# A change to a kernel

A Trainium2 kernel in raw Bass. Each change is traced through the code before it is run; then its result is given, and at the end why.

## The inputs

The reference program's inputs, by name, type and shape:

~~~text
L0_attn_hidden_states: float32 [8, 512, 128]
L0_attn_norm_w: float32 [128]
L0_attn_in_proj_w: float32 [128, 5152]
L0_attn_conv_w: float32 [3072, 4]
L0_attn_conv_b: float32 [3072]
L0_attn_dt_bias: float32 [32]
L0_attn_A_log: float32 [32]
L0_attn_D: float32 [32]
L0_attn_gate_norm_w: float32 [2048]
L0_attn_out_proj_w: float32 [2048, 128]
L0_ffn_ln1_g: float32 [128]
L0_ffn_ln1_b: float32 [128]
L0_ffn_w1: float32 [512, 128]
L0_ffn_b1: float32 [512]
L0_ffn_ln2_g: float32 [512]
L0_ffn_ln2_b: float32 [512]
L0_ffn_w2: float32 [128, 512]
L0_ffn_b2: float32 [128]
~~~

## The kernel

This version passes the check below. Parts that the changes do not touch are left out, as marked.

~~~python
from contextlib import ExitStack
import numpy as np
import concourse.bass as bass
from concourse import mybir
F32 = mybir.dt.float32
F32R = mybir.dt.float32r
BF16 = mybir.dt.bfloat16
ALU = mybir.AluOpType
ACT = mybir.ActivationFunctionType
AX_X = mybir.AxisListType.X
P = 128
NB, S, DM = 8, 512, 128
H, HP, G, NS, KW = 32, 64, 8, 64, 4
DI = H * HP
CH = S // P
NCH = NB * CH
UNITS, R = G // 2, 4
SLOTS = UNITS * R
TILES = 10
CONVS = 6
# ... lines 21 to 24 left out
Z0, X0, B0, C0, DT0 = 0, DI, 2 * DI, 2 * DI + G * NS, 2 * DI + 2 * G * NS
DPROJ = DT0 + H
# ... lines 27 to 95 left out
def build(nc, hid_in, norm_w, in_w, conv_w, conv_b, dt_bias, a_log, d_skip, gnorm_w, out_w,
          ln1_g, ln1_b, w1, b1, ln2_g, ln2_b, w2, b2, out):
    ctx = ExitStack()
    with ctx:
# ... lines 100 to 103 left out
        def sem(name):
            return ctx.enter_context(nc.semaphore(name))
        ident4 = sb("ident4", [P, S])
        ident = ident4[:, 0:P]
        sel = sb("sel", [96, SLOTS, 2 * P], BF16)
# ... lines 109 to 113 left out
        w_out = sb("w_out", [P, SLOTS, DM])
        nw = sb("nw", [P, 1])
        cw = sb("cw", [P, UNITS, CONVS, KW])
        cb_bias = sb("cb_bias", [P, UNITS, CONVS])
        dskip = sb("dskip", [P, SLOTS])
        gnw = sb("gnw", [P, SLOTS])
        dtb = sb("dtb", [P, H])
        alog = sb("alog", [P, H])
        aexp = sb("aexp", [P, 2, H])
# ... lines 123 to 131 left out
        dt_all = sb("dt_all", [P, NCH, H])
        da_parts = sb("da_parts", [96, NB * S], BF16)
        pr_parts = sb("pr_parts", [96, NB * S], BF16)
# ... lines 135 to 143 left out
        chan = sb("chan", [P, 2 * CONVS - 1, S])
# ... lines 145 to 161 left out
        def chan_of(q, t):
            return 0 if t == 0 else 1 + (CONVS - 1) * (q % 2) + t - 1
# ... lines 164 to 172 left out
        raw_w2 = gated[:, :, :, :].rearrange("p a b s -> p (a b s)")[:, 2048:2048 + DPROJ - 4096]
        work = chan[:, :, :].rearrange("p a s -> p (a s)")
        gflat = gated[:, :, :, :].rearrange("p a b s -> p (a b s)")
        gate_flat, cdec_flat = (t.rearrange("p a s -> p (a s)") for t in (gate[:, :, :], cdec[:, :, :]))
        quarter = [gate_flat[:, 0:1024], gate_flat[:, 1024:2048], cdec_flat[:, 0:1024], cdec_flat[:, 1024:2048]]
        xg = [t.rearrange("p (c d) -> p c d", d=DM) for t in quarter]
        wk = [t.rearrange("p a s -> p (a s)") for t in (xdt[:, 0:2, :], xdt[:, 2:4, :], ssum[:, :, :], cbs[:, :, :])] + [gflat[:, 0:1024]]
        stat = gflat[:, 1024:2048]
        bn_in = stat[:, 0:6 * NCH].rearrange("p (c k) -> p c k", k=6)
        mv_in = stat[:, 192:192 + 2 * NCH].rearrange("p (c k) -> p c k", k=2)
        mean, var = mv_in[:, :, 0], mv_in[:, :, 1]
        var_eps, root, newton, r1, r2, r12, res_scale, res_bias = (stat[:, 256 + 32 * i:288 + 32 * i] for i in range(8))
        ones_p = stat[:, 512:640]
        da3 = work[:, 4096:5632].bitcast(BF16).rearrange("p (k b i) -> p k b i", k=3, b=NB)
        pr3 = raw_w[:, 2048:3584].bitcast(BF16).rearrange("p (k b i) -> p k b i", k=3, b=NB)
        xn_cm = (sq, rbs)
        w_dt = raw_w2[:, DT0 - 4096:DT0 - 4096 + H]
        prod = raw_w[:, 1024:2048]
        zeros = bt[:, 0, :]
        da_cols, pr_cols = (t[:, :].rearrange("p (c b i) -> p c b i", c=CH, b=NB) for t in (da_parts, pr_parts))
        w_loaded = [sem(f"w_loaded_{q}") for q in range(UNITS)]
        aux_loaded = sem("aux_loaded")
        w2_loaded = sem("w2_loaded")
        wo_loaded = sem("wo_loaded")
        small_loaded = sem("small_loaded")
        x_loaded = [sem(f"x_loaded_{i}") for i in range(4)]
        consts = sem("consts")
        ident_done = sem("ident_done")
# ... lines 201 to 206 stand in the diff
        in_stats = sem("in_stats")
        in_aggr = sem("in_aggr")
        rstep_v = sem("rstep_v")
        rstep_a = sem("rstep_a")
        xn_done = sem("xn_done")
        xn_t = sem("xn_t")
        xn_copied = sem("xn_copied")
        resid = sem("resid")
        w_norm = sem("w_norm")
        whi = sem("whi")
        wlo = sem("wlo")
        raw_parts = sem("raw_parts")
        raw_parts_v = sem("raw_parts_v")
        da_part = sem("da_part")
        da_rest = sem("da_rest")
        da_third = sem("da_third")
        pr_part = sem("pr_part")
        pr_rest = sem("pr_rest")
        pr_third = sem("pr_third")
        da_moved = sem("da_moved")
        pr_moved = sem("pr_moved")
        dt_mm = sem("dt_mm")
        dt_raw = sem("dt_raw")
        dtstep_v = sem("dtstep_v")
        dtstep_a = sem("dtstep_a")
        pr_t = sem("pr_t")
        wo_scaled = sem("wo_scaled")
# ... lines 234 to 350 left out
        def squares(i, half):
            return result_bank(i, half)[:, 2 * WCOL:2 * WCOL + 4].rearrange("p (c k) -> p c k", k=2)[:, :, 0:1]
        def reach(eng, s, value):
            if value > 0:
                eng.wait_ge(s, value)
        def item(i):
            return 0 <= i < NB
        def tile_sources(q):
            found = []
            bsrc = raw_w2[:, P * q:P * q + P]
            csrc = raw_w2[:, G * NS + P * q:G * NS + P * q + P]
            found.append((0, (bsrc, lambda w: w[:, q, 0, :])))
            found.append((1, (csrc, lambda w: w[:, q, 1, :])))
            for t0, at in ((2, X0), (CONVS, Z0)):
                src = raw_w[:, at + 512 * q:at + 512 * q + 512].rearrange("p (a r d) -> p r a d", a=2, r=R)
                found.append((t0, (src, lambda w, t0=t0: w[:, q, t0:t0 + R, :].rearrange("p r (a d) -> p r a d", a=2))))
            return found
        NSMALL = 2 + 2 * UNITS * 2 + 4 + 4
        def conv_of(b, ci):
            return (sq, rbs)[ci - 4][:, :] if b == 0 and ci in (4, 5) else conv[:, ci % 4, :]
        def misc_position(kind, n, k=0):
            return [j for j, x in enumerate(MISC) if x[0] == n and x[1] == kind][k]
        def misc_of(kind, n, k=0):
            return misc_bank[misc_position(kind, n, k) % 2][:, :]
        block = ctx.enter_context(nc.Block())
        @block.sync
        def _(sp):
# ... lines 378 to 390 stand in the diff
                    half = slice(HP * a, HP * a + HP)
                    for q in range(UNITS):
                        sp.dma_start(cw[half, q, 2:CONVS, :],
                                     conv_w[0:DI].rearrange("(q a r p) k -> q a p r k", q=UNITS, a=2, r=R)[q, a]).then_inc(small_loaded, 16)
                        sp.dma_start(cb_bias[half, q, 2:CONVS],
                                     conv_b[0:DI].rearrange("(q a r p) -> q a p r", q=UNITS, a=2, r=R)[q, a]).then_inc(small_loaded, 16)
                for t, at in ((0, DI), (1, DI + G * NS)):
                    sp.dma_start(cw[:, :, t, :], conv_w[at:at + G * NS].rearrange("(q p) k -> p q k", p=P)).then_inc(small_loaded, 16)
                    sp.dma_start(cb_bias[:, :, t], conv_b[at:at + G * NS].rearrange("(q p) -> p q", p=P)).then_inc(small_loaded, 16)
                sp.dma_start(fg1[:, :], ln1_g.rearrange("(p o) -> p o", o=1)).then_inc(small_loaded, 16)
                for k in range(2):
                    sp.dma_start(fb1[:, k:k + 1], ln1_b.rearrange("(p o) -> p o", o=1)).then_inc(small_loaded, 16)
# ... lines 403 to 408 stand in the diff
                    sp.dma_start(w_out[HP * a:HP * a + HP, R * q:R * q + R, :], src[:, q]).then_inc(wo_loaded, 16)
            for i in range(4):
                sp.wait_ge(xn_done, 8 * i + 8)
                sp.dma_start(xn_dram[:, 8 * i:8 * i + 8, :], raw_t(i)).then_inc(xn_stored, 16)
            with nc.allow_non_contiguous_dma(reason="small parameters"):
                for a in range(2):
                    half = slice(HP * a, HP * a + HP)
                    for q in range(UNITS):
                        sp.dma_start(gnw[half, R * q:R * q + R],
                                     gnorm_w.rearrange("(q a r p) -> q a p r", q=UNITS, a=2, r=R)[q, a]).then_inc(aux_loaded, 16)
                        sp.dma_start(dskip[half, R * q:R * q + R],
                                     d_skip.rearrange("(q a r) -> q a r", q=UNITS, a=2)[q, a:a + 1].broadcast_to([HP, R])).then_inc(aux_loaded, 16)
            for i in range(4):
                sp.wait_ge(resid, 8 * i + 8)
                sp.dma_start(res_dram[:, 8 * i:8 * i + 8, :], xg[i]).then_inc(res_stored, 16)
            for k in range(3):
                if k == 2:
# ... lines 426 to 435 stand in the diff
                    sp.wait_ge(pr_part, k + 1)
                for c in range(CH):
                    sp.dma_start(pr_parts[H * k:H * k + H, NB * P * c:NB * P * c + NB * P],
                                 pr3[H * c:H * c + H, k, :, :].rearrange("p b i -> p (b i)")).then_inc(pr_moved, 16)
            sp.wait_ge(res_stored, 64)
            sp.wait_ge(xn_stored, 64)
            def batch(b):
                if following(b) is not None:
                    if b > 0:
                        sp.wait_ge(xnt_ready, b)
                    sp.dma_start(xn_stage[:, :, :], xn_dram[:, bass.ds((b + 1) * CH, CH), :]).then_inc(staged, 16)
                if not (isinstance(b, int) and b == 0):
                    sp.wait_ge(x1_done, b)
                    sp.dma_start(x1_dram[:, bass.ds((b - 1) * CH, CH), :], r_stage[:, :, :]).then_inc(x1_stored, 16)
                    sp.wait_ge(x1_stored, b * 16)
                sp.dma_start(r_stage[:, :, :], res_dram[:, bass.ds(b * CH, CH), :]).then_inc(res_loaded, 16)
            batch(0)
            for b in range(1, NB - 1):
                batch(b)
            batch(NB - 1)
            sp.wait_ge(silu_done, NB * NCONV)
            sp.dma_start(qw[:, 0, :].rearrange("p (t d) -> p t d", d=DM), w1.rearrange("(t p) d -> p t d", p=P)).then_inc(q_load, 16)
            sp.dma_start(qw[:, 1, :], w2).then_inc(q_load, 16)
            sp.dma_start(b2row[:, :], b2.rearrange("(o h) -> o h", o=1).broadcast_to([P, DM])).then_inc(b2_load, 16)
            def load(i):
                sp.dma_start(fx[i], x1_dram[:, CH * i:CH * i + CH, :]).then_inc(f_loaded[i], 16)
# ... lines 462 to 467 left out
            sp.wait_ge(skipped, NB * SLOTS - 5)
            sp.dma_start(b2beta, ln2_b.rearrange("(o h) -> o h", o=1).broadcast_to([P, HID])).then_inc(rows_load, 16)
            sp.wait_ge(xdt_done, 2 * CH * NB * SLOTS)
            load(2)
            load(3)
            sp.wait_ge(m_done, NB * SLOTS)
            load(4)
            load(5)
            sp.wait_ge(gated_done, NB * SLOTS - 3)
            load(6)
            for i in range(NB):
                sp.wait_ge(f_out, CH * i + CH)
                sp.dma_start(out[i].rearrange("(c p) d -> p c d", p=P), fx[i]).then_inc(f_stored, 16)
            sp.wait_ge(f_stored, 16 * NB)
        @block.gpsimd
        def _(gp):
            gp.memset(ident4[:, :], 0.0).then_inc(consts, 1)
            gp.memset(neghalf[:, :], -0.5).then_inc(consts, 1)
            gp.memset(eps_c[:, :], EPS).then_inc(consts, 1)
            gp.memset(zeros, 0.0).then_inc(consts, 1)
            gp.memset(blockones[:, :], 0.0).then_inc(consts, 1)
            gp.wait_ge(consts, 5)
            i4 = ident4[:, :].rearrange("p (c i) -> p c i", c=CH)
            gp.affine_select(out=i4, in_=i4, compare_op=ALU.not_equal, fill=1.0, base=0,
                             pattern=[[0, CH], [-1, P]], channel_multiplier=1).then_inc(ident_done, 1)
            gp.wait_ge(ident_done, 1)
# ... lines 494 to 503 stand in the diff
                for k, (t0, src) in enumerate(tile_sources(q)):
# ... lines 505 to 520 stand in the diff
                def gate_product():
                    if yy is None:
                        return
                    bb, m = yy
                    v, mr = divmod(m, R)
                    after(gp, gate_done, SLOTS, bb, m)
                    after(gp, skipped, SLOTS, bb, m)
                    gp.tensor_tensor(gated[:, v % 2, mr, :], gated[:, v % 2, mr, :], gate[:, mr, :], ALU.mult).then_inc(gated_done, 1)
                def normalise():
                    if back(b, n, LAG_NORM) is None:
                        return
                    bb, m = back(b, n, LAG_NORM)
                    if b == NB and m >= LATE_M:
                        return
                    v = m // R
                    after(gp, rbc_copied, UNITS, bb, v)
                    after(gp, sq_done, SLOTS, bb, m)
                    gp.tensor_tensor(gated[:, v % 2, m % R, :], gated[:, v % 2, m % R, :], rbs[:, :], ALU.mult).then_inc(normed, 1)
                def decay_product():
                    if back(b, n, LAG_M) is None:
                        return
                    bb, m = back(b, n, LAG_M)
                    mq, mr = divmod(m, R)
                    after(gp, cb_copied, 2 * UNITS, bb, 2 * mq + 1)
                    after(gp, xw_done, NXW * SLOTS, bb, NXW * (m + 1) - 1)
                    gp.tensor_tensor(lm[:, mr, :, :], lm[:, mr, :, :], cbs[:, :, :], ALU.mult).then_inc(m_done, 1)
                def square_sum():
# ... lines 548 to 595 left out
                if not item(i):
                    return
                total = fsq[0][i % 2]
                gp.wait_ge(f_add_v, i + 1)
                for t in range(2, HT):
                    gp.wait_ge(f_sq, HT * i + t + 1)
                    reach(gp, f_add, (HT - 2) * i + t - 2)
                    gp.tensor_tensor(total, total, fsq[t][0], ALU.add).then_inc(f_add, 1)
            def step(i):
                hidden_root(i - 2)
                add_bias(i - 1)
                row_root(i + 2)
                add_squares(i)
            for n in range(SLOTS):
                slot(0, n)
            for b in range(1, NB - 1):
                for n in range(SLOTS):
                    slot(b, n)
            for n in range(SLOTS):
                slot(NB - 1, n)
            for n in range(SLOTS):
                slot(NB, n)
                if n == 2:
                    row_root(0)
                if n == 5:
                    row_root(1)
                for i in POOL_STEPS.get(n, ()):
# ... lines 623 to 628 stand in the diff
                act.wait_ge(rstep_v, ROOT_STEPS[k])
                act.activation(root, var_eps, ACT.Sqrt).then_inc(rstep_a, 1)
            def raw_copy(b):
                act.wait_ge(xn_t, b + 1)
                if b >= 2:
                    act.wait_ge(dt_mm, b - 1)
                act.activation(xn_cm[b % 2][:, :], bank[b % 2][:, :], ACT.Copy).then_inc(xn_copied, 1)
            def scale_weights(q):
                act.wait_ge(w_loaded[q], 16)
                for at in (X0, Z0):
# ... lines 639 to 645 stand in the diff
                fq, t = CONV_ORDER[k]
                act.wait_ge(proj_ready, k + 1)
                act.wait_ge(small_loaded, NSMALL * 16)
                if k >= 4:
# ... lines 650 to 682 stand in the diff
            act.wait_ge(rstep_v, ROOT_ALL)
            for i in range(4):
                for c in range(8):
# ... lines 686 to 691 stand in the diff
            for h in range(2):
                act.wait_ge(pr_t, 4 * h + 4)
                act.activation(da3[:, 0, 4 * h:4 * h + 4, 1:P], bank[2 + h][:, :].rearrange("p (b i) -> p b i", i=P)[:, :, 1:P],
                               ACT.Copy).then_inc(da_part, 1)
            act.wait_ge(da_rest, 2)
# ... lines 697 to 702 stand in the diff
            def expand_root(b, n):
                if back(b, n, LAG_FACTOR) is None:
                    return
                bb, m = back(b, n, LAG_FACTOR)
                v = m // R
                after(act, rstd_done, UNITS, bb, v)
                after(act, rbc_ready, UNITS, bb, v - 1)
                act.activation(rexp[:, :, :], rtok[:, :].unsqueeze(2).broadcast_to([P, 2 * CH, HP]), ACT.Copy).then_inc(rexp_done, 1)
            def slot(b, n):
                q, r = divmod(n, R)
                real = not (isinstance(b, int) and b == NB)
                ssd = back(b, n, LAG_SSD)
                def weigh():
                    if back(b, n, LAG_M) is None:
                        return
                    bb, m = back(b, n, LAG_M)
                    mr = m % R
                    after(act, scanned, 2 * SLOTS, bb, 2 * m + 1)
                    xdt_there(act, bb, m)
                    after(act, s_ready, SLOTS, bb, m - 2)
                    for c in range(CH - 1):
                        for a in range(2):
                            half = slice(HP * a, HP * a + HP)
                            act.activation(xw[:, mr % 2, c, half], xdt[:, mr, P * c + HP * a:P * c + HP * a + HP], ACT.Copy,
                                           scale=lm[:, mr, a, P * c + P - 1:P * c + P]).then_inc(xw_done, 1)
                def convolve():
                    if not real or (b == 0 and n < R):
                        return
                    for t in PLAN[r]:
# ... lines 732 to 734 left out
                        act.activation(conv_of(b, ci), tile_bank(b, n, t)[:, :], ACT.Identity,
                                       scale=cw[:, q, t, KW - 1:KW], bias=cb_bias[:, q, t:t + 1]).then_inc(acc_init, 1)
# ... lines 737 to 753 left out
                def scale_x():
# ... lines 755 to 759 left out
                    for c in range(CH):
                        for a in range(2):
# ... lines 762 to 764 left out
                            act.activation(xdt[:, r, at:at + HP], misc_of("xt", n)[:, at:at + HP], ACT.Copy, scale=dt_h).then_inc(xdt_done, 1)
# ... lines 766 to 779 left out
                def next_high():
# ... lines 781 to 783 left out
                    act.activation(xn_of(xn_hi, following(b)), misc_of("xn", n), ACT.Copy).then_inc(hi_done, 1)
                def copy_variance():
# ... lines 786 to 791 left out
                    act.activation(vtok[:, :], misc_of("var", n)[:, 0:2 * CH], ACT.Identity, scale=1.0 / (DI // G),
                                   bias=eps_c[:, 0:1]).then_inc(var_copied, 1)
                def copy_bt():
# ... lines 795 to 800 left out
                    act.activation(bt[:, :, :], misc_of("bt", n).rearrange("p (c d) -> p c d", c=CH), ACT.Copy).then_inc(bt_copied, 1)
# ... lines 802 to 808 left out
                def copy_cb():
# ... lines 810 to 813 left out
                    for a in range(2):
                        after(act, cb_ready, 2 * UNITS, bb, 2 * v + a)
                        after(act, m_done, SLOTS, bb, m - 1)
                        act.activation(cbs[:, a, :], misc_of("cb", n, a), ACT.Copy).then_inc(cb_copied, 1)
                def copy_factor():
# ... lines 819 to 827 left out
                    act.activation(rbs[:, :], misc_of("rbc", n), ACT.Copy).then_inc(rbc_copied, 1)
# ... lines 829 to 865 left out
            def gelu(i, t):
# ... lines 867 to 871 left out
                act.activation(fge[:, i % 2, t, :], h_bank[t % 2][:, :], ACT.Gelu, scale=qs[:, 12:13],
# ... lines 873 to 878 left out
                    reach(act, f_mm2, i - 1)
                elif t == 1:
                    reach(act, f_add_v, i)
                else:
                    reach(act, f_add, (HT - 2) * (i - 1) + t - 1)
                act.activation(fsq[t][i % 2], fge[:, i % 2, t, :], ACT.Square).then_inc(f_sq, 1)
            def high_rows(i):
                if not item(i):
                    return
                act.wait_ge(f_t, i + 1)
                reach(act, f_mm1, HT * (i - 1))
                act.activation(fhi[i % 2], bank[0][:, :], ACT.Copy, scale=fg1[:, :]).then_inc(f_hi, 1)
            def step(i):
                gelu(i, 0)
                gelu(i, 1)
                high_rows(i + 1)
                hidden_square(i, 0)
                gelu(i, 2)
                hidden_square(i, 1)
                gelu(i, 3)
                if i == 1:
                    expand_root(NB, 9)
                hidden_square(i, 2)
                hidden_square(i, 3)
            for n in range(R):
                slot(0, n)
            act.wait_ge(res_stored, 64)
# ... lines 906 to 915 stand in the diff
                for n in range(SLOTS):
                    slot(b, n)
            for n in range(SLOTS):
                slot(NB - 1, n)
            for n in range(SLOTS):
                slot(NB, n)
                if n == 1:
                    act.wait_ge(q_load, 32)
                    for k in range(2):
                        act.activation(qt[:, k, :], qw[:, k, :], ACT.Abs, accum_out=qs[:, k:k + 1]).then_inc(q_abs, 1)
                if n == 4:
                    act.wait_ge(q_t, 1)
                    act.wait_ge(q_ones, 2)
                    act.activation(w1q[:, :], bank[2][:, :], ACT.Identity, bias=q_magic).then_inc(q_copied, 1)
                if n == 6:
                    for k in range(2):
                        act.wait_ge(q_rows, k + 1)
                        act.activation(qw[:, 0, :], (qw[:, 1, :], qt[:, 1, :])[k], ACT.Copy, accum_out=qs[:, 16 + k:17 + k]).then_inc(q_acc, 1)
                        act.wait_ge(q_acc, k + 1)
                if n == 7:
                    high_rows(0)
                for i in ACT_STEPS.get(n, ()):
                    step(i)
                if n == 7:
                    act.wait_ge(q_t, 2)
                    act.activation(w2x[:, :, 0:DM], bank[3][:, :].rearrange("p (t d) -> p t d", d=DM), ACT.Copy).then_inc(q_copied, 1)
        @block.vector
        def _(dve):
            V = nc.vector
            V.memset(ones_p, 1.0).then_inc(ones_done, 1)
            V.memset(da3[:, :, :, 0:1].rearrange("p k b i -> p (k b) i"), 0.0)
# ... lines 947 to 960 left out
            for k, r in enumerate((r1, r2)):
# ... lines 962 to 968 left out
                if k == 0:
                    dve.wait_ge(col_sum, 1)
                    V.scalar_tensor_tensor(out=w_dt, in0=bank[7][:, 0:H], scalar=-1.0 / DM, in1=w_dt,
# ... lines 972 to 1002 left out
            def slot(b, n):
# ... lines 1004 to 1092 left out
                elif r == 2:
                    taps(0, 2)
                    state_step(0)
                    taps(2, 3)
                    state_step(1)
                    taps(3, 4)
                    chunk_ends()
                    taps(4, 5)
                    state_step(2)
                    taps(5, 6)
                else:
                    state_step(0)
                    taps(0, 1)
                    chunk_ends()
                    taps(1, 2)
                    state_step(1)
                    taps(2, 3)
                    state_step(2)
                if yy is not None:
                    skip()
                if b == NB and n >= LATE_M + LAG_NORM - SLOTS and back(b, n, LAG_NORM) is not None:
                    bb, m = back(b, n, LAG_NORM)
                    v = m // R
                    after(dve, rbc_copied, UNITS, bb, v)
                    after(dve, sq_done, SLOTS, bb, m)
                    V.tensor_tensor(gated[:, v % 2, m % R, :], gated[:, v % 2, m % R, :], rbs[:, :], ALU.mult).then_inc(normed_v, 1)
                if n == XN_SLOT and following(b) is not None:
# ... lines 1120 to 1126 stand in the diff
                V.tensor_tensor(raw3[:, 16 * k:16 * k + 16, :], bank[2 + k][:, :].rearrange("p (c h) -> p c h", h=H),
# ... lines 1128 to 1133 stand in the diff
            series = log1p_series()
            dve.wait_ge(dtstep_a, 1)
            chain(V.tensor_scalar(wk[2], wk[1], -0.5, None, ALU.add))
            chain(V.tensor_scalar(wk[3], wk[2], series[-1], None, ALU.mult))
            for c in series[-2:0:-1]:
                chain(V.scalar_tensor_tensor(out=wk[3], in0=wk[3], scalar=c, in1=wk[2], op0=ALU.add, op1=ALU.mult))
            chain(V.scalar_tensor_tensor(out=wk[3], in0=wk[3], scalar=series[0], in1=wk[1], op0=ALU.add, op1=ALU.mult))
            chain(V.tensor_tensor(dt_all[:, :, :].rearrange("p c h -> p (c h)"), wk[3], wk[0], ALU.add))
            dve.wait_ge(dtstep_a, 2)
            w4 = wk[4].rearrange("p (c h) -> p c h", h=H)
            chain(V.tensor_tensor(w4, dt_all[:, :, :], aexp[:, 0:1, :].broadcast_to([P, NCH, H]), ALU.mult))
            chain(V.scalar_tensor_tensor(out=w4, in0=w4, scalar=200.0, in1=aexp[:, 1:2, :].broadcast_to([P, NCH, H]),
                                         op0=ALU.min, op1=ALU.mult))
            assert step == DT_STEPS, step
            slot(0, 2)
            rest = [wk[k].rearrange("p (b i) -> p b i", b=NB) for k in (2, 3)]
            dve.wait_ge(wlo, 4 * UNITS)
            for h in range(2):
                dve.wait_ge(da_part, h + 1)
                V.tensor_tensor(rest[0][:, 4 * h:4 * h + 4, :], bank[2 + h][:, :].rearrange("p (b i) -> p b i", i=P),
                                da3[:, 0, 4 * h:4 * h + 4, :], ALU.subtract).then_inc(da_rest, 1)
# ... lines 1155 to 1163 stand in the diff
            V.tensor_tensor(pr3[:, 2, :, :], rest[1], pr3[:, 1, :, :], ALU.subtract).then_inc(pr_third, 1)
            dve.wait_ge(res_stored, 64)
            dve.wait_ge(xn_stored, 64)
            dve.wait_ge(aux_loaded, 16 * 4 * UNITS)
            def row_stats(i):
                if not item(i):
                    return
                if i < NB - 1:
                    dve.wait_ge(f_loaded[i], 16)
                else:
                    dve.wait_ge(x1_done, NB)
                reach(dve, f_xn, CH * i)
                for c in range(CH + 1):
                    if c > 0:
                        dve.wait_ge(f_xstats, CH * i + c)
                    if c < CH:
                        V.bn_stats(bn_x[:, c, :], fx[i][:, c, :]).then_inc(f_xstats, 1)
                    if c > 0:
                        V.bn_aggr(mv_x[:, c - 1, :], bn_x[:, c - 1, :]).then_inc(f_xaggr, 1)
            def row_normalise(i):
                if not item(i):
                    return
                dve.wait_ge(f_xr, i + 1)
                reach(dve, f_t, i - 1)
                if i == 0:
                    dve.wait_ge(skipped, NB * SLOTS - R)
                if i == 1:
# ... lines 1191 to 1235 left out
            for n in range(R, SLOTS):
                if n == R + 2:
                    dve.wait_ge(pr_moved, MOVES)
                slot(0, n)
            for b in range(1, NB - 1):
                for n in range(SLOTS):
                    slot(b, n)
# ... lines 1243 to 1280 left out
            for n in range(SLOTS):
                slot(NB - 1, n)
            for n in range(SLOTS):
                slot(NB, n)
# ... lines 1285 to 1309 left out
        def _(pe):
# ... lines 1311 to 1316 left out
            def dt_products(b):
                pe.wait_ge(xn_copied, b + 1)
                pe.wait_ge(wdt_done, 1)
                for c in range(CH):
                    at = H * (CH * (b % 4) + c)
                    last = MM(bank[2 + b // 4][:, at:at + H], xn_cm[b % 2][:, P * c:P * c + P], w_dt, start=True, stop=True)
# ... lines 1323 to 1363 left out
                        break
                if pt == "z":
                    after(pe, gate_done, SLOTS, *who)
                else:
                    after(pe, tap, NTAP, bb, TAP[pn // R, pt, KW - 1])
            def project(b, n, t, who):
                q = n // R
                bb, m = who
                if isinstance(b, int) and b == 0 and n < R:
                    out_b = tile_bank(b, n, t)[:, :]
                else:
                    proj_free(b, proj_position(n, t))
                    out_b = proj_bank[proj_position(n, t) % 2][:, :]
                tile = (m // R, CONVS + m % R) if t == "z" else (q, t)
                wh, wl = w_hi[:, tile[0], tile[1], :], w_lo[:, tile[0], tile[1], :]
                if (q, t) == CONV_ORDER[0]:
                    after(pe, lo_done, 1, b, 0)
                hi, lo = xn_of(xn_hi, bb), xn_of(xn_lo, bb)
                MM(out_b, wh, hi, start=True, stop=False)
                MM(out_b, wh, lo, start=False, stop=False)
                MM(out_b, wl, hi, start=False, stop=True).then_inc(z_ready if t == "z" else proj_ready, 1)
            def spread(bb, m, k):
                i = 3 * m + k
                pm, pk = divmod(i - 2, 3)
                if pk < 2:
                    after(pe, scanned, 2 * SLOTS, bb, 2 * pm + pk)
                else:
# ... lines 1391 to 1397 stand in the diff
                first = (0, P, HP)[k]
                MM(bc_bank[i % 2][:, :].rearrange("p (c i) -> p c i", c=CH), sel[:, m, first:first + P],
                   (pr_cols if k == 2 else da_cols)[:, :, bb, :], start=True, stop=True).then_inc(bc_ready, 1)
            def slot(b, n):
                q, r = divmod(n, R)
                real = not (isinstance(b, int) and b == NB)
                ssd = back(b, n, LAG_SSD)
                ahead = back(b, n + 1, LAG_SSD)
                yy = back(b, n, LAG_Y)
                if isinstance(b, int) and (b, n) == (0, R):
                    pe.wait_ge(tap, NTAP // UNITS)
                def transposes():
                    if ssd is None:
                        return
                    bb, m = ssd
                    mq, mr = divmod(m, R)
                    after(pe, silu_done, NCONV, bb, CONV_ORDER.index((mq, 2 + mr)))
                    misc_free(b, n, "xt")
                    for c in range(CH):
                        last = TR(misc_of("xt", n)[:, P * c:P * c + P], chan[:, chan_of(mq, 2 + mr), P * c:P * c + P], ident)
                    last.then_inc(xt_ready, 1)
                def tiles():
                    if real:
                        for t in PLAN[r]:
                            project(b, n, t, (b, n))
                def states():
                    st = back(b, n, LAG_STATE)
# ... lines 1425 to 1436 left out
                def out_product():
# ... lines 1438 to 1444 left out
                    if m == 0:
                        after(pe, x1_done, 1, bb, -1)
                        pe.wait_ge(wo_scaled, SLOTS)
                    for c in range(CH):
                        tok = slice(P * c, P * c + P)
                        last = MM(out_bank[:, tok], gated[:, (m // R) % 2, m % R, tok], w_out[:, m, :],
# ... lines 1451 to 1640 left out
                pe.wait_ge(x_loaded[b // 2], 16)
                if b >= 2:
                    pe.wait_ge(xn_copied, b - 1)
                for c in range(CH):
                    last = TR(bank[b % 2][:, P * c:P * c + P], xg[b // 2][:, CH * (b % 2) + c, :], ident)
                last.then_inc(xn_t, 1)
            raw_transposes(0)
            raw_transposes(1)
            pe.wait_ge(w_norm, 1)
            pe.wait_ge(ones_done, 1)
            MM(bank[7][:, 0:H], ones_p, w_dt, start=True, stop=True).then_inc(col_sum, 1)
            for b in range(2, NB):
                raw_transposes(b)
                dt_products(b - 2)
                if b == 6:
                    pe.wait_ge(xn_done, CH)
                    for c in range(CH):
                        last = TR(bank[6][:, P * c:P * c + P], raw_t(0)[:, c, :], ident)
                    last.then_inc(xn0_t, 1)
            dt_products(NB - 2)
            dt_products(NB - 1)
            pe.wait_ge(wlo, 4)
            for n in range(R):
                for t in PLAN[n]:
                    project(0, n, t, (0, n))
            pe.wait_ge(dtstep_a, 3)
            pe.wait_ge(dt_raw, 2)
            for b in range(NB):
                last = TR(bank[2 + b // 4][:, P * (b % 4):P * (b % 4) + P], wk[4][:, P * b:P * b + P], ident).then_inc(pr_t, 1)
            pe.wait_ge(wlo, 4 * UNITS)
            spread(0, 0, 0)
            spread(0, 0, 1)
            for n in range(R, SLOTS):
                slot(0, n)
            for b in range(1, NB - 1):
                for n in range(SLOTS):
                    slot(b, n)
            for n in range(SLOTS):
                slot(NB - 1, n)
            for n in range(SLOTS):
                slot(NB, n)
                if n == 2:
                    pe.wait_ge(q_abs, 2)
                    pe.wait_ge(q_ones, 1)
                    pe.wait_ge(gate_done, NB * SLOTS - 2)
                    MM(bank[0][:, 0:2], ones, qs[:, 0:2], start=True, stop=True).then_inc(q_tot, 1)
                if n == 4:
                    pe.wait_ge(q_one, 1)
                    pe.wait_ge(cdec_done, NB * SLOTS)
                    for t in range(HT):
                        last = TR(bank[2][:, P * t:P * t + P], qt[:, 0, P * t:P * t + P], ident)
                    last.then_inc(q_t, 1)
                if n == 5:
                    pe.wait_ge(q_copied, 1)
                    for t in range(HT):
                        last = MM(bank[3][:, 2 * t:2 * t + 2], w1q[:, P * t:P * t + P].bitcast(F32), fb1[:, :], start=True, stop=True)
                    last.then_inc(q_b1, 1)
                if n == 6:
                    row_transposes(0)
                for i in PE_STEPS.get(n, ()):
# ... lines 1701 to 1727 left out
~~~

## The check

Each version is built for the chip and then run in the instruction-level simulator with its race detector on. The run must end, and the outputs must be finite and agree with the reference within bounds. A version can fail by a data race, a semaphore race, a deadlock, NaN or inf, wrong values, a read of memory that it has not written, or a refusal by the build. The simulator fills memory that was never written with NaN and refuses most reads of bytes that still belong to an earlier tile.

## Change 1, to the kernel above

~~~diff
--- before.py
+++ after.py
@@ -201,6 +201,8 @@
         sel_done = sem("sel_done")
         ones_done = sem("ones_done")
         warm = sem("warm")
+        wdt_loaded = sem("wdt_loaded")
+        sel_copied = sem("sel_copied")
         col_sum = sem("col_sum")
         wdt_done = sem("wdt_done")
         xn0_t = sem("xn0_t")
@@ -378,13 +380,12 @@
             x_v = hid_in.rearrange("b (c p) d -> p (b c) d", p=P)
             for i in range(4):
                 sp.dma_start(xg[i], x_v[:, 8 * i:8 * i + 8, :]).then_inc(x_loaded[i], 16)
-            sp.dma_start(raw_w2, in_w[:, 4096:DPROJ]).then_inc(w2_loaded, 16)
+            sp.dma_start(raw_w2[:, 0:DT0 - 4096], in_w[:, 4096:DT0]).then_inc(w2_loaded, 16)
             w_v, raw_v = (t.rearrange("p (k f) -> p k f", k=2) for t in (in_w[:, 0:4096], raw_w))
             def load_unit(q):
                 sp.dma_start(raw_v[:, :, 512 * q:512 * q + 512], w_v[:, :, 512 * q:512 * q + 512]).then_inc(w_loaded[q], 16)
             load_unit(0)
             with nc.allow_non_contiguous_dma(reason="small parameters"):
-                sp.dma_start(nw[:, :], norm_w.rearrange("(p o) -> p o", o=1)).then_inc(w2_loaded, 16)
                 sp.dma_start(dtb[:, :], dt_bias.rearrange("(o h) -> o h", o=1).broadcast_to([P, H])).then_inc(small_loaded, 16)
                 sp.dma_start(alog[:, :], a_log.rearrange("(o h) -> o h", o=1).broadcast_to([P, H])).then_inc(small_loaded, 16)
                 for a in range(2):
@@ -403,6 +404,9 @@
                 sp.dma_start(b1p[:, :], b1.rearrange("(t p) -> p t", p=P)).then_inc(small_loaded, 16)
             for q in range(1, UNITS):
                 load_unit(q)
+            sp.wait_ge(sel_done, UNITS)
+            for k in (1, 2):
+                sp.dma_start(sel[32 * k:32 * k + 32, :, :], sel[0:32, :, :]).then_inc(sel_copied, 16)
             for a in range(2):
                 src = out_w.rearrange("(q a r p) d -> a p q r d", q=UNITS, a=2, r=R)[a]
                 for q in range(UNITS):
@@ -426,10 +430,10 @@
                     sp.wait_ge(da_third, 1)
                 else:
                     sp.wait_ge(da_part, 2 + k)
-                for c in range(CH):
+                for c in range(CH if k < 2 else 2):
                     sp.dma_start(da_parts[H * k:H * k + H, NB * P * c:NB * P * c + NB * P],
                                  da3[H * c:H * c + H, k, :, :].rearrange("p b i -> p (b i)")).then_inc(da_moved, 16)
-            for k in range(3):
+            for k in (1, 2):
                 if k == 2:
                     sp.wait_ge(pr_third, 1)
                 else:
@@ -494,10 +498,10 @@
             for a in range(2):
                 gp.memset(blockones[HP * a:HP * a + HP, a:a + 1], 1.0).then_inc(consts, 1)
                 gp.wait_ge(consts, 6 + a)
-            gp.memset(sel[:, :, :], 0.0).then_inc(consts, 1)
+            gp.memset(sel[0:32, :, :], 0.0).then_inc(consts, 1)
             gp.wait_ge(consts, 8)
-            def select_rows(k, q):
-                part = sel[32 * k:32 * k + 32, :, :].rearrange("k (q r) (a c) -> k q r a c", r=R, a=2)
+            def select_rows(q):
+                part = sel[0:32, :, :].rearrange("k (q r) (a c) -> k q r a c", r=R, a=2)
                 gp.affine_select(out=part[:, q], in_=part[:, q], compare_op=ALU.not_equal, fill=1.0, base=-8 * q,
                                  pattern=[[-1, R], [-4, 2], [0, P]], channel_multiplier=1).then_inc(sel_done, 1)
             def low_weights(q):
@@ -505,16 +509,10 @@
                     gp.wait_ge(whi, 4 * q + k + 1)
                     gp.tensor_tensor(src[1](w_lo), src[0], src[1](w_hi).bitcast(F32), ALU.subtract).then_inc(wlo, 1)
             for q in range(UNITS):
-                select_rows(0, q)
+                select_rows(q)
             gp.wait_ge(sel_done, UNITS)
-            low_weights(0)
-            for k in (1, 2):
-                gp.wait_ge(wlo, 4 * k)
-                for q in range(UNITS):
-                    select_rows(k, q)
-                gp.wait_ge(sel_done, UNITS * (k + 1))
-                low_weights(k)
-            low_weights(3)
+            for q in range(UNITS):
+                low_weights(q)
             def slot(b, n):
                 q, r = divmod(n, R)
                 yy = back(b, n, LAG_SUM)
@@ -623,6 +621,9 @@
                     step(i)
         @block.scalar
         def _(act):
+            with nc.allow_non_contiguous_dma(reason="small parameters"):
+                act.dma_start(nw[:, :], norm_w.rearrange("(p o) -> p o", o=1)).then_inc(wdt_loaded, 16)
+                act.dma_start(w_dt, in_w[:, DT0:DPROJ]).then_inc(wdt_loaded, 16)
             act.wait_ge(consts, 3)
             act.activation(root[:, 0:8], eps_c[:, :], ACT.Sqrt).then_inc(warm, 1)
             def take_root(k):
@@ -639,7 +640,7 @@
                     src = raw_w[:, at + 512 * q:at + 512 * q + 512]
                     act.activation(src, src, ACT.Copy, scale=nw[:, :]).then_inc(w_norm, 1)
             def high_weights(q):
-                act.wait_ge(w_norm, 2 * q + 3)
+                act.wait_ge(w_norm, 2 * q + 4)
                 for t0, src in tile_sources(q):
                     act.activation(src[1](w_hi), src[0], ACT.Copy).then_inc(whi, 1)
             def start_tile(k):
@@ -650,33 +651,32 @@
                     act.wait_ge(dt_mm, NB)
                 act.activation(conv_of(0, k), bank[FIRST_BANKS[k]][:, :], ACT.Identity,
                                scale=cw[:, fq, t, KW - 1:KW], bias=cb_bias[:, fq, t:t + 1]).then_inc(acc_init, 1)
-            act.wait_ge(w2_loaded, 32)
-            act.activation(raw_w2, raw_w2, ACT.Copy, scale=nw[:, :]).then_inc(w_norm, 1)
+            act.wait_ge(wdt_loaded, 32)
+            act.activation(w_dt, w_dt, ACT.Copy, scale=nw[:, :]).then_inc(w_norm, 1)
             for b in range(4):
                 raw_copy(b)
+            act.wait_ge(w2_loaded, 16)
+            act.activation(raw_w2[:, 0:DT0 - 4096], raw_w2[:, 0:DT0 - 4096], ACT.Copy, scale=nw[:, :]).then_inc(w_norm, 1)
+            raw_copy(4)
             take_root(0)
-            raw_copy(4)
+            scale_weights(0)
             take_root(1)
-            scale_weights(0)
             raw_copy(5)
             high_weights(0)
             raw_copy(6)
             act.wait_ge(xn0_t, 1)
             act.activation(xn_hi[:, 0, :], bank[6][:, :], ACT.Copy).then_inc(hi_done, 1)
             raw_copy(7)
+            for k in range(CONVS):
+                start_tile(k)
             scale_weights(1)
-            start_tile(0)
             act.wait_ge(dt_raw, 3)
             act.activation(wk[1], wk[0], ACT.Abs).then_inc(raw_parts, 1)
             act.wait_ge(raw_parts, 1)
             act.activation(wk[1], wk[1], ACT.Exp, scale=-1.0).then_inc(dtstep_a, 1)
-            start_tile(1)
-            start_tile(2)
             act.wait_ge(dt_aux, 2)
             act.activation(aexp[:, :, :], aexp[:, :, :], ACT.Exp).then_inc(dtstep_a, 1)
             high_weights(1)
-            for k in range(3, CONVS):
-                start_tile(k)
             for q in range(2, UNITS):
                 scale_weights(q)
                 high_weights(q)
@@ -686,6 +686,10 @@
                     k = 8 * i + c
                     act.activation(xg[i][:, c, :], xg[i][:, c, :], ACT.Identity, scale=res_scale[:, k:k + 1],
                                    bias=res_bias[:, k:k + 1]).then_inc(resid, 1)
+            act.wait_ge(wo_loaded, 16 * 2 * UNITS)
+            act.wait_ge(aux_loaded, 16 * 4 * UNITS)
+            for k in range(SLOTS):
+                act.activation(w_out[:, k, :], w_out[:, k, :], ACT.Copy, scale=gnw[:, k:k + 1]).then_inc(wo_scaled, 1)
             act.wait_ge(dtstep_v, DT_STEPS)
             act.activation(wk[4], wk[4], ACT.Exp, scale=-1.0).then_inc(dtstep_a, 1)
             rest = [wk[k].rearrange("p (b i) -> p b i", b=NB) for k in (2, 3)]
@@ -697,6 +701,14 @@
             act.activation(da3[:, 1, :, 1:P], rest[0][:, :, 1:P], ACT.Copy).then_inc(da_part, 1)
             act.wait_ge(pr_scan, NB)
             act.activation(pr3[:, 0, :, :], prod.rearrange("p (b i) -> p b i", b=NB), ACT.Copy).then_inc(pr_part, 1)
+            act.wait_ge(pr_part, 1)
+            for c in range(CH):
+                act.dma_start(pr_parts[0:H, NB * P * c:NB * P * c + NB * P],
+                              pr3[H * c:H * c + H, 0, :, :].rearrange("p b i -> p (b i)")).then_inc(pr_moved, 16)
+            act.wait_ge(da_third, 1)
+            for c in (2, 3):
+                act.dma_start(da_parts[2 * H:3 * H, NB * P * c:NB * P * c + NB * P],
+                              da3[H * c:H * c + H, 2, :, :].rearrange("p b i -> p (b i)")).then_inc(da_moved, 16)
             act.wait_ge(pr_rest, 1)
             act.activation(pr3[:, 1, :, :], rest[1], ACT.Copy).then_inc(pr_part, 1)
             act.wait_ge(xn_stored, 64)
@@ -906,10 +918,6 @@
             act.wait_ge(da_moved, MOVES)
             act.wait_ge(pr_third, 1)
             slot(0, R)
-            act.wait_ge(wo_loaded, 16 * 2 * UNITS)
-            act.wait_ge(aux_loaded, 16 * 4 * UNITS)
-            for k in range(SLOTS):
-                act.activation(w_out[:, k, :], w_out[:, k, :], ACT.Copy, scale=gnw[:, k:k + 1]).then_inc(wo_scaled, 1)
             for n in range(R + 1, SLOTS):
                 slot(0, n)
             for b in range(1, NB - 1):
@@ -1120,7 +1128,6 @@
                     after(dve, hi_done, 1, b, 1)
                     V.tensor_tensor(xn_of(xn_lo, following(b)), misc_of("xn", n), xn_of(xn_hi, following(b)).bitcast(F32),
                                     ALU.subtract).then_inc(lo_done, 1)
-            slot(0, 0)
             raw3 = wk[0].rearrange("p (c h) -> p c h", h=H)
             for k in range(2):
                 dve.wait_ge(dt_mm, 4 * k + 4)
@@ -1128,6 +1135,7 @@
                                 r12[:, 16 * k:16 * k + 16].unsqueeze(2).broadcast_to([P, 16, H]), ALU.mult).then_inc(dt_raw, 1)
             dve.wait_ge(dt_raw, 2)
             V.tensor_tensor(raw3, raw3, dtb[:, :].unsqueeze(1).broadcast_to([P, NCH, H]), ALU.add).then_inc(dt_raw, 1)
+            slot(0, 0)
             slot(0, 1)
             dve.wait_ge(raw_parts, 1)
             chain(V.tensor_scalar(wk[0], wk[0], 0.0, None, ALU.max))
@@ -1155,9 +1163,9 @@
                 for b in range(4 * h, 4 * h + 4):
                     V.tensor_tensor_scan(prod[:, P * b:P * b + P], bank[2 + h][:, P * (b % 4):P * (b % 4) + P], zeros[:, :], 1.0,
                                          ALU.mult, ALU.add).then_inc(pr_scan, 1)
-            slot(0, 3)
             dve.wait_ge(da_part, 3)
             V.tensor_tensor(da3[:, 2, :, 1:P], rest[0][:, :, 1:P], da3[:, 1, :, 1:P], ALU.subtract).then_inc(da_third, 1)
+            slot(0, 3)
             dve.wait_ge(pr_part, 1)
             V.tensor_tensor(rest[1], prod.rearrange("p (b i) -> p b i", b=NB), pr3[:, 0, :, :], ALU.subtract).then_inc(pr_rest, 1)
             dve.wait_ge(pr_part, 2)
@@ -1391,7 +1399,8 @@
                     after(pe, cdec_done, SLOTS, bb, pm)
                 if isinstance(bb, int) and (bb, m, k) == (0, 0, 0):
                     pe.wait_ge(da_moved, MOVES)
-                    pe.wait_ge(sel_done, 3 * UNITS)
+                    pe.wait_ge(sel_done, UNITS)
+                    pe.wait_ge(sel_copied, 32)
                     pe.wait_ge(pr_scan, NB)
                 if (bb, m, k) == (0, 0, 2):
                     pe.wait_ge(pr_moved, MOVES)
~~~

### Trace

1. The hunks, in order.
- Semaphores `wdt_loaded` and `sel_copied` are new.
- SP loads `raw_w2[:, 0:DT0 - 4096]` (1024 columns) instead of 1056. The `nw` load leaves SP, so `w2_loaded` totals 16.
- SP waits `sel_done` 4, then copies `sel[0:32]` to rows 32:64 and 64:96.
- SP moves 2 of 4 third-part `da` blocks, and `pr` parts 1 and 2 only.
- Pool clears and selects `sel[0:32]` only, then runs all `low_weights`.
- ACT loads `nw` and `w_dt`; `high_weights` waits `w_norm` 2q+4; the preamble is reordered.
- ACT scales `w_out` earlier and issues four `pr_parts` and two `da_parts` DMAs.
- DVE moves `slot(0, 0)` after `dt_raw` and `slot(0, 3)` after `da_third`.
- PE waits `sel_done` 4 and `sel_copied` 32.

2. Weights load. `DT0` = 5120 and `DPROJ` = 5152. `w_dt` is `raw_w2[:, 1024:1056]`, so SP's and ACT's DMAs are disjoint and together fill the 1056 columns. `act.wait_ge(wdt_loaded, 32)` needs both ACT DMAs in full. The Trainium skill's DMA engines page says only the full count shows that all data landed; 32 is the full count of two. `w2_loaded` now reaches 16 and its printed waiter asks for 16.

3. `w_norm` counts. The `w_dt` scale gives 1, the `raw_w2` scale 2, unit 0 gives 4, unit 1 gives 6, unit 3 gives 10. `high_weights(0)` waits 4 and `high_weights(3)` waits 10. PE's `pe.wait_ge(w_norm, 1)` precedes the product with `w_dt`, which is what count 1 now covers. DVE rewrites `w_dt` after `col_sum`, and ACT scales columns 0:1024: different bytes.

4. Does `raw_copy(4)` before `take_root(0)` close a cycle? It waits `xn_t` 5 and `dt_mm` 3. The third product group needs `xn_copied` 3 and `wdt_done`. The old order already ran `raw_copy(2)` and `raw_copy(3)`, waiting `dt_mm` 1 and 2, before `take_root(0)`. So `wdt_done` cannot depend on that root. PE at b=4 needs `xn_copied` 3 for its transpose and product. No cycle results.

5. Next on ACT: `scale_weights(0)` needs only `w_loaded[0]`. `raw_copy(5)` needs `dt_mm` 4, given by PE at b=5 with `xn_copied` 4. `raw_copy(6)` needs `xn_t` 7 and `dt_mm` 5, both reached by PE at b=6 before it waits `xn_done`. `raw_copy(7)` needs `dt_mm` 6, which PE gives at b=7.

6. The six `start_tile` calls now run together. PE must reach `proj_ready` 6: it needs `wlo` 4, from Pool's `low_weights(0)`, from `whi` 4, from `high_weights(0)`, all earlier. These projections use unit 0 only. Tiles 4 and 5 write `sq` and `rbs`, the old `xn_cm`, and wait `dt_mm` NB, so the reads by `dt_products` are finished. `conv_of` gives six distinct buffers, so no tap has to free one first. `dt_raw` 3 comes from DVE before `slot(0, 0)` and needs `dt_mm` 8, earlier loads and earlier steps of ACT, so ACT's following wait is met too.

7. `sel`. Pool's memset still brings `consts` to 8. Each old 32-row part used the same pattern and base, with the channel index counted within the part, so three copies of rows 0:31 are equal to the old contents. SP's wait on `sel_done` 4 precedes the copies, and Pool reaches 4 before any `whi` wait. PE waits `sel_copied` 32 for two DMAs before the first `spread`. Every row of 32:96 is covered.

8. Move counts. `da_moved`: SP 4+4+2, ACT 2, total 12 DMAs, as before. `pr_moved`: SP 4+4, ACT 4, also 12. The value of `MOVES` is left out, but the total is unchanged and the printed waiters use only `MOVES`. ACT waits `pr_part` 1 before reading `pr3[:, 0]`, and `da_third` before reading `da3[:, 2]`. SP waits `pr_part` 2 for part 1, then `pr_third`. The two engines' destinations differ in rows or columns.

9. New ACT wait on `da_third`, a cycle? DVE needs `da_part` 3, which ACT gives before `pr_scan`, and the scans, which need `pr_t` from PE after `dtstep_a` 3. ACT has given all of these. DVE's `slot(0, 3)` needs the six initial tiles, already issued. Then `pr_part` 1 is present, `pr_rest` follows, and ACT continues.

10. `w_out` scaling moved before `dtstep_a` 3. `aux_loaded` reaches 16 DMAs × 16 = 256, and those sit on SP behind `xn_done` 32. The printed ACT, Pool and PE preambles do not increment `xn_done`; it falls in DVE's left-out part. SP's `resid` waits come after the aux loads, and ACT has issued all `resid` anyway. `wo_loaded` 128 sits behind the `sel` wait only. The moved waits travel with the loop.

11. The removed order: before, `da_third`, hence `da_moved`, implied that DVE had finished `slot(0, 3)`. Now PE may run `spread(0, 0, 0)` and `spread(0, 0, 1)` while DVE still reads slot 3's projection bank; `pe.wait_ge(tap, NTAP // UNITS)` comes only in `slot(0, R)`. Do the banks meet? `bc_bank` is in left-out lines. At the end PE waits `cdec_done` for all slots before writing `bank[2]`, and the first spread waits `pr_scan`, the last reader of banks 2 and 3. Both point to banks 2 and 3. `FIRST_BANKS` cannot hold these: PE projects all six tiles without waiting for `dt_raw`, while banks 2 and 3 still hold dt products. So the spreads and slot 3's taps use different banks, as the PSUM page requires for engines working at once.

12. Does ACT depend on the same lost order? It waits `pr_third`, which DVE gives after `slot(0, 3)`, before `slot(0, R)`. `da3` lies at `chan` planes 8 to 10. Unit 0 uses planes 0 to 5, and unit 1's planes 6 to 10 come after `da_moved` `MOVES`. `pr3` reuse keeps the `pr_moved` wait.

13. `slot(0, 0)` after `raw3`: `raw3` writes `wk[0]`, a view of `xdt`, which the printed lines write only on ACT, later. Item 0's `lo_done`, needed by PE's first projection, does not appear among the DVE lines after `slot`'s definition, so it stands in DVE's left-out opening and is not delayed by this move.

14. Weighing: every changed count is matched, and no cycle is found. The riskiest new overlap is the first spreads against slot 3's taps; `pe.wait_ge(pr_scan, NB)` with the `cdec_done` wait before `bank[2]` places them in other banks. What remains is left-out aliasing and bank tables. The forecast is a pass.

Verdict before the run: it passes the check (chance of passing: 85 in 100).

### Result

The version passed the check. It also gave the right result on a Trainium2 chip.

## Why change 1 passed

A near version deadlocked:

~~~text
DeadlockException: Deadlock detected!
simulate(): machine quiescent with 17 timeline(s) still parked — deadlock:
  core 0 I-11554: parked on SemWait { wait: SyncWait { sync_type: semaphore, id: 114, ant_name: Some("sel_done"), wait_mode: sem_ge_imm, wait_value: Some(12), wait_reg: None }, receive_overhead_ns: 12 }
  core 0 I-158: parked on SemWait { wait: SyncWait { sync_type: semaphore, id: 151, ant_name: Some("xnt_ready"), wait_mode: sem_ge_imm, wait_value: Some(1), wait_reg: None }, receive_overhead_ns: 0 }
[cut]
~~~

From that version to this one:

~~~diff
--- before.py
+++ after.py
@@ -1400,5 +1400,6 @@
                 if isinstance(bb, int) and (bb, m, k) == (0, 0, 0):
                     pe.wait_ge(da_moved, MOVES)
-                    pe.wait_ge(sel_done, 3 * UNITS)
+                    pe.wait_ge(sel_done, UNITS)
+                    pe.wait_ge(sel_copied, 32)
                     pe.wait_ge(pr_scan, NB)
                 if (bb, m, k) == (0, 0, 2):
@@ -1677,5 +1678,4 @@
                 last = TR(bank[2 + b // 4][:, P * (b % 4):P * (b % 4) + P], wk[4][:, P * b:P * b + P], ident).then_inc(pr_t, 1)
             pe.wait_ge(wlo, 4 * UNITS)
-            pe.wait_ge(sel_copied, 32)
             spread(0, 0, 0)
             spread(0, 0, 1)
~~~

The easiest break was the count on `sel_done`. Pool used to run `select_rows(k, q)` for three values of k, giving 12 increments. It now runs `select_rows(q)` for four values of q, so the semaphore stops at 4 and nothing printed adds more. The line that keeps this right is `pe.wait_ge(sel_done, UNITS)`, which asks for 4. `pe.wait_ge(sel_copied, 32)` beside it covers rows 32 to 95, which two SP copies now fill for 16 each.

The near version still had `pe.wait_ge(sel_done, 3 * UNITS)`. Its message names `sel_done` with `wait_value: Some(12)` on I-11554, likely PE's wait in the first `spread`. A greater-or-equal wait above the last value reached parks for ever; code and message together give this rule. SP's parked wait on `xnt_ready` 1, in `batch(1)`, is likely downstream of the stalled PE.

The near version already had the `sel_copied` wait, placed just before `spread(0, 0, 0)`. Moving it inside `spread` keeps it ahead of the first product and is not what ends the deadlock.

The trace in hindsight. The forecast was right. Steps 1 and 7 decided it: `sel_done` reaches 4, SP and PE both wait 4, and two copies bring `sel_copied` to 32. They did not spell out that the old 12 would now hang, but their counts close that risk. Step 13 is too broad in one clause: DVE also writes that part of `xdt`, in `chain(V.tensor_scalar(wk[0], wk[0], 0.0, None, ALU.max))`, but only after `slot(0, 1)`, so its conclusion stands. Recounted: `w_norm` 1, 2, 4, 6, 8, 10; 12 DMAs each on `da_moved` and `pr_moved`; `aux_loaded` 256; `wo_loaded` 128.

Steps 10 and 13 placed `xn_done` and `lo_done` in left-out DVE lines, and step 11 inferred `bc_bank` from printed waits. The pass settles their ordering doubts for the simulator. The correct chip result is one observation and does not by itself prove the banks disjoint.

To carry over. When a change replaces repeated producer instructions by copies, recount the producer's semaphore and check every remaining wait on it against the new total, then check that consumers also wait for the copies' full count.
